# A change to a kernel

A Trainium2 kernel in raw Bass. Each change is traced through the code before it is run; then its result is given, and at the end why.

## The inputs

From the reference program:

~~~python
kernel_name = 'mk_sandwich_d2_jaxref_r8_96af5b'
~~~

The reference program's inputs, by name, type and shape:

~~~text
L0_attn_hidden_states: float32 [2, 512, 512]
L0_attn_in_proj_w: float32 [10304, 512]
L0_attn_conv_weight: float32 [6144, 4]
L0_attn_conv_bias: float32 [6144]
L0_attn_dt_bias: float32 [64]
L0_attn_A_log: float32 [64]
L0_attn_D: float32 [64]
L0_attn_norm_weight: float32 [4096]
L0_attn_out_proj_w: float32 [512, 4096]
L0_ffn_gate_t: int32 [1792, 512]
L0_ffn_up_t: int32 [1792, 512]
L0_ffn_down_t: int32 [512, 1792]
L0_ffn_gate_s: float32 [1792]
L0_ffn_up_s: float32 [1792]
L0_ffn_down_s: float32 [512]
L1_attn_Wq: float32 [512, 512]
L1_attn_bq: float32 [512]
L1_attn_Wk: float32 [512, 512]
L1_attn_bk: float32 [512]
L1_attn_Wv: float32 [512, 512]
L1_attn_bv: float32 [512]
L1_attn_Wo: float32 [512, 512]
L1_attn_bo: float32 [512]
L1_ffn_gate_w: float32 [512, 8]
L1_ffn_expert_w: float32 [8, 512, 512]
~~~

## The kernel

This version passes the check below. Parts that the changes do not touch are left out, as marked.

~~~python
import numpy as np
import concourse.bass as bass
from concourse import mybir
from concourse.alu_op_type import AluOpType as ALU
from contextlib import ExitStack
F32 = mybir.dt.float32
F32R = mybir.dt.float32r
BF16 = mybir.dt.bfloat16
I32 = mybir.dt.int32
U32 = mybir.dt.uint32
ACT = mybir.ActivationFunctionType
AX = mybir.AxisListType.X
P = 128
DM = 512
KT = DM // P
NB, L = 2, 512
NT = NB * L // P
CH = L // P
# ... lines 19 to 31 left out
NE = 8
# ... lines 33 to 37 left out
class Count:
    def __init__(self, sem):
        self.sem, self.n = sem, 0
    def inc(self, instruction):
        self.n += 1
        instruction.then_inc(self.sem, 1)
        return self.n
def program(nc, hidden, w_conv, w_gate, w_dt, conv_w, conv_b, dt_bias, A_log, Dskip, norm_w, w_out,
            ff_gu, ff_dn, gate_s, up_s, down_s, wq, wk, bqk, wv, bv, wo, bo, gate_w, expert_w, out):
    ctx = ExitStack()
    with ctx:
# ... lines 49 to 52 left out
        banks = ctx.enter_context(nc.psum_tensor("banks", [P, 8, 512], F32))
        def bk(i):
            return banks[:, i, :]
# ... lines 56 to 71 left out
        after = sb("after", [P, P], F32R)
# ... lines 73 to 170 left out
        rw = sc("rw", [P, KT, NE])
        which = sc("which", [P, NE])
        tilesat = sc("tilesat", [P, NE])
        earlier = sc("earlier", [P, NE, NE])
# ... lines 175 to 201 left out
        lg8 = sd("lg8", [P, NT, NE])
        topi = sd("topi", [P, NT, NE], U32)
# ... lines 204 to 228 left out
        dt_ps, dve_step, dt_act, dt_cum = sem("dt_ps"), sem("dve_step"), sem("dt_act"), sem("dt_cum")
# ... lines 230 to 253 left out
        lg_ps, ch_ready, rank_ps, place_ready, list_ps, list_ready = (sem(s) for s in (
            "lg_ps", "ch_ready", "rank_ps", "place_ready", "list_ps", "list_ready"))
        ew_in = [sem(f"ew_in{n}") for n in range(4)]
        e_hi, e_lo_pool, e_lo_dve = sem("e_hi"), sem("e_lo_pool"), sem("e_lo_dve")
# ... lines 258 to 264 left out
        xnT = yb
# ... lines 266 to 301 left out
            return eng.tensor_tensor(o, full, high.bitcast(F32), ALU.subtract)
        def hid_part(t, q):
            return t[:, q % 2, q // 2 * L:(q // 2 + 1) * L]
        def conv_tiles(s, last):
            if s in (0, 1, 2):
                return (CT + 2 * s, CT + 2 * s + 1)
            if s in (4, 5, 6) and not last:
                return (NB * CT + 2 * (s - 4), NB * CT + 2 * (s - 4) + 1)
            return ()
        CONV_BANKS = (0, 2)
        def gate_of(s, last):
            if s == 0:
                return 0, KT - 1
            if s <= KT:
                return 1, s - 1
            return (0, s - KT - 1) if s < NT and not last else None
        def gate_kept(b, j):
            return sg[:, j, :, :] if b else sg[:, :, j, :]
        def gate_at(i):
            b, t = i // CH % NB, i % CH
            return sg[:, :, t, :] if b else sg[:, t, :, :]
        def kt(ap):
            return ap.rearrange("p (k t) -> p k t", k=KT)
        def at_least(eng, s, n):
            if not isinstance(n, int) or n > 0:
                eng.wait_ge(s, n)
        def conv_made(g, s, last):
            return NB * CT * g + CT + sum(len(conv_tiles(r, last)) for r in range(s))
        def entered(g, i):
            return (CH - 1) * NB * g + (CH - 1) * (i // CH)
        QUADS = AT * NB * 2
        UNITS = 8 * QUADS
        A_AHEAD, B_AHEAD, O_BACK = 6, 10, 12
        def unit(n):
            return n // 8, n % 8 // 2, n % 2
        def scores(n):
            qi = unit(n)[1]
            kw = (qi + 1) * P
            if qi < 2:
                return bk(2 * (n % 2))[:, 0:2 * kw].rearrange("p (j k) -> p j k", j=2)
            return banks[:, 2 * (n % 2):2 * (n % 2) + 2, 0:kw]
        def heads_of(quad):
            b, t, u = quad // 8, quad // 2 % AT, quad % 2
            return b, t * HT + 4 * u
        def pieces(n):
            m, s = n // 16, n % 16
            for w, at in ((0, (0, 1, 2, 3)), (1, (5, 6, 7, 8))):
                if s in at and m + 1 < AT * NB:
                    return m + 1, w, at.index(s)
            return None
        def out_step(n):
            for i, at in enumerate((8 * 8 + 10, 8 * 10 + 10, 8 * 12 + 10, 8 * 14 + 1)):
                if at <= n < at + 5:
                    return i, n - at
            return None, None
        def norm_step(n):
            for i, at in enumerate((8 * 10 + 4, 8 * 12 + 4, 8 * 14 + 4 - 1, 8 * 14 + 8)):
# ... lines 359 to 369 stand in the diff
            for k in range(KT):
                nc.scalar.copy(ewh[:, e, k, :], eraw[e][:, k, :]).then_inc(e_hi, 1)
        def expert_low(eng, e, k):
            eng.wait_ge(e_hi, KT * E_ORDER.index(e) + k + 1)
            return low(eng, ewl[:, e, k, :], eraw[e][:, k, :], ewh[:, e, k, :])
        SEL = 9 + 4 + 1
        def q_stacked(quad):
            return 16 * 6 * (quad // 2 + 1)
        def k_stacked(quad):
            return 16 * 12 * (quad // 2 + 1)
        def group_steps(eng, step):
            for s in range(NT):
                step(0, s, True, False)
            with eng.Fori(1, G - 1) as g:
                for s in range(NT):
                    step(g, s, False, False)
            for s in range(NT + 2):
                step(G - 1, s, False, True)
        def heads(row):
            return cur[:, row, :].unsqueeze(2).to_broadcast([P, HG, HP])
        @block.sync
        def _(sp):
            for i in range(NT):
                sp.dma_start(x[:, i, :], hidden[i * P:(i + 1) * P, :]).then_inc(x_in, 16)
            sp.dma_start(wdt[:, :, :], w_dt).then_inc(wdt_in, 16)
            sp.dma_start(bcast[:, 0, :], dt_bias.partition_broadcast(P)).then_inc(small_in, 16)
            sp.dma_start(bcast[:, 1, :], A_log.partition_broadcast(P)).then_inc(small_in, 16)
            sp.dma_start(skip_in, Dskip.partition_broadcast(P)).then_inc(small_in, 16)
            sp.dma_start(par[:, :, 0:CT * KC], conv_w).then_inc(small_in, 16)
            sp.dma_start(par[:, :, CT * KC:CT * KC + CT], conv_b).then_inc(small_in, 16)
            sp.dma_start(par[:, :, CT * KC + CT:], norm_w).then_inc(small_in, 16)
            sp.dma_start(conv_stage(0), w_conv[0]).then_inc(wc_in, 16)
            norm_wait(sp, 0, "xn", NT)
            sp.dma_start(gate_stage, w_gate[0]).then_inc(wg_in, 16)
            halves = grownT.rearrange("(g k u) t -> u g k t", k=KT, u=2)
            def grown_load(g, i):
                at_least(sp, yo_used, entered(g, i) + i % CH - 1)
                for u in range(2):
                    sp.dma_start(grown[HP * u:HP * u + HP, :, :],
                                 halves[u][bass.ds(g, 1), :, i * P:(i + 1) * P].rearrange("g k t -> (g k) t").partition_broadcast(HP)
                                 ).then_inc(grown_in, 16)
            sp.wait_ge(dt_act, 7)
            sp.dma_start(grownT.rearrange("h (b t) -> h b t", b=NB), xtok[0:H, :, :]).then_inc(small_in, 16)
            sp.wait_ge(wg_lo, KT)
            sp.dma_start(out_stage, w_out[0]).then_inc(wo_in, 16)
            sp.wait_ge(small_in, 16 * 7)
            with sp.Fori(0, G - 1) as g:
                grown_load(g, 1)
                grown_load(g, 2)
                sp.wait_ge(wo_lo, KT * g + KT)
                sp.dma_start(conv_stage(1), w_conv[bass.ds(g + 1, 1)]).then_inc(wc_in, 16)
                grown_load(g, 3)
                sp.wait_ge(wc_lo, 2 * g + KT + 2)
                sp.wait_ge(wc_lo2, g + 1)
                sp.dma_start(gate_stage, w_gate[bass.ds(g + 1, 1)]).then_inc(wg_in, 16)
                grown_load(g, 5)
                sp.wait_ge(wg_lo, KT * g + 2 * KT)
# ... lines 427 to 455 left out
            if STAGES >= 3:
# ... lines 457 to 462 left out
                sp.dma_start(rw[:, :, :], gate_w).then_inc(wide_in, 16)
# ... lines 464 to 518 left out
        def norm_round(q, n, start=0):
# ... lines 520 to 522 left out
            if q and n < NT:
                tile_done(nc.vector, q, n)
                d.inc(nc.vector.bn_stats(stats[:, 0, n, :], entering(q, n)))
                moments.append((0, n))
            i = n - lag
            if q < STAGES and start <= i < NT:
                nc.vector.wait_ge(x_in, 16 * NT) if q == 0 else norm_wait(nc.vector, q, "x", i + 1)
                d.inc(nc.vector.bn_stats(stats[:, 1, i, :], x[:, i, :]))
# ... lines 531 to 542 left out
            if moments:
                nc.vector.wait_ge(d.sem, at)
                for w, i in moments:
                    at = d.inc(nc.vector.bn_aggr(mv[:, w, i, :], stats[:, w, i, :]))
# ... lines 547 to 550 left out
        ROUNDS = NT + 3
# ... lines 552 to 598 left out
        def _(pool):
# ... lines 600 to 681 left out
            for n in range(NT - 1, ROUNDS):
                norm_pool(1, n)
            if STAGES >= 2:
                norm_wait(pool, 1, "tr", NT)
                pool.memset(acc[:, :, :], 0.0).then_inc(consts, 1)
                if STAGES >= 3:
                    c = Count(sel_ready)
                    def made(instruction):
                        c.inc(instruction)
# ... lines 691 to 710 left out
                        pool.wait_ge(aw_hi, k + 1)
                        low(pool, awl[:, k, :], awr[:, k, :], awh[:, k, :]).then_inc(aw_lo, 1)
                    for w in range(2):
                        pool.wait_ge(aq_hi, w + 1)
                        low(pool, aql[:, w, :, :], aqr[:, w, :, :], aqh[:, w, :, :]).then_inc(aq_lo, 1)
                for n in range(-2, ROUNDS):
                    if n >= 0:
                        norm_pool(2, n)
                    i = n + 2
                    if i < NT:
                        pool.wait_ge(down_added, 4 + NT * (FP - 1) + i + 1)
                        pool.tensor_tensor(acc[:, i, :], acc[:, i, :], dsb[:, :], ALU.mult).then_inc(f_scaled, 1)
            if STAGES >= 3:
                pool.memset(v[:, :, AH * VW:], 0.0).then_inc(sel_ready, 1)
                pool.memset(v[:, :, 0:AH * VW].rearrange("p n (h d) -> p n h d", h=AH)[:, :, :, HD:], 1.0).then_inc(sel_ready, 1)
                pool.wait_ge(sel_ready, SEL + 2)
                pool.memset(qs[3 * 32:P, :, :, :].bitcast(F32), 0.0).then_inc(sel_ready, 1)
                def padded(quad):
                    if quad >= 2:
                        pool.wait_ge(s_ready, 8 * (quad - 1))
                    for p2 in range(2):
                        for r, part in enumerate((qh, qh, ql)):
                            for j in range(2):
                                row, at = 32 * (2 * (quad % 2) + p2) + HD * j, 32 * r + HD * j
                                pool.dma_start(kz[at:at + HD, quad % 2, p2, j, :].bitcast(F32),
                                               part[row:row + HD, quad // 2 % 2, 1, :].bitcast(F32)).then_inc(k_in[quad % 2], 16)
                def weights_low(m):
                    for w in range(2):
                        pool.wait_ge(aq_hi, 2 * m + w + 1)
                        low(pool, aql[:, w, :, :], aqr[:, w, :, :], aqh[:, w, :, :]).then_inc(aq_lo, 1)
                def early_norm(i):
                    norm_wait(pool, 3, "var0", i + 1)
                    pool.tensor_tensor(rs[:, 0, i:i + 1], ve[:, 0, i:i + 1], mhalf[:, 0:1], ALU.pow).then_inc(nsem["rstd0"], 1)
                    norm_wait(pool, 3, "out", i + 1)
                    pool.tensor_tensor(x[:, i, :], x[:, i, :], acc[:, i, :], ALU.add).then_inc(nsem["x"], 1)
                    norm_wait(pool, 3, "var1", i + 1)
                    pool.tensor_tensor(rs[:, 1, i:i + 1], ve[:, 1, i:i + 1], mhalf[:, 0:1], ALU.pow).then_inc(nsem["rstd1"], 1)
                pool.wait_ge(qk_l, 2)
                padded(0)
                pool.wait_ge(sel_ready, SEL + 3)
                weights_low(1)
                for k in range(KT):
                    pool.wait_ge(aw_hi, KT + k + 1)
                    low(pool, awl[:, k, :], awr[:, k, :], awh[:, k, :]).then_inc(aw_lo, 1)
                padded(1)
                for m in range(1, AT * NB):
                    pool.wait_ge(qk_l, 2 * m + 2)
                    padded(2 * m)
                    if m + 1 < AT * NB:
                        weights_low(m + 1)
                    padded(2 * m + 1)
                    if m >= AT + 1:
                        early_norm(m - AT - 1)
                early_norm(CH - 1)
                lows = [(e, k) for e in POOL_LOWS for k in range(KT)]
                for e, k in lows[:KT]:
# ... lines 767 to 775 stand in the diff
                    pool.indirect_dma_start(xg[:, j % GATHERED, :], None, xnd[:, :], bass.IndirectOffsetOnAxis(
                        ap=row_from[:, j:j + 1].bitcast(U32), axis=0)).then_inc(rows_in[j % 4], 16)
                def scatter(j):
                    pool.wait_ge(yb_out, j + 1)
                    if j >= 2:
                        pool.wait_ge(yd_out[j % 2], 16 * (j // 2))
                    pool.indirect_dma_start(yd[:, :], bass.IndirectOffsetOnAxis(ap=row_to[:, j:j + 1].bitcast(U32), axis=0),
                                            yb[:, j % 4, :], None).then_inc(yd_out[j % 2], 16)
                pool.wait_ge(xn_out, 16 * NT)
                pool.wait_ge(list_ready, 2)
                for j in range(GATHERED):
                    gather(j)
                pool.wait_ge(list_ready, 3)
                for j in range(SLOT_TILES):
                    if j + GATHERED < SLOT_TILES:
                        pool.wait_ge(xg_tr, j + 1)
                        gather(j + GATHERED)
                    scatter(j)
                for n in range(ROUNDS):
                    norm_pool(4, n)
        @block.scalar
        def _(act):
            for i in range(NT):
                norm_high(0, i)
                if i == KT - 1:
                    act.wait_ge(wdt_in, 16)
                    nc.scalar.copy(wdth, wdt).then_inc(wdt_hi, 1)
                    act.wait_ge(wc_in, 16)
                if i >= KT - 1 and i < 2 * KT - 1:
                    k = i - KT + 1
                    nc.scalar.copy(wch[:, k, :], conv_stage(0)[:, k, :]).then_inc(wc_hi, 1)
            def first_tap(n, q):
                act.wait_ge(h_ready, n + 1)
                if not (isinstance(n, int) and n < 2):
                    act.wait_ge(xbc_ready, n - 1)
                nc.scalar.activation(tap[:, q % 2, :], bk(CONV_BANKS[q % 2]), ACT.Identity,
                                     bias=parg[:, CT * KC + q:CT * KC + q + 1],
                                     scale=parg[:, KC * q + KC - 1:KC * q + KC]).then_inc(tap0, 1)
            def tanh(n, q):
                act.wait_ge(taps, 3 * n + 3)
                if not (isinstance(n, int) and n < 1):
                    act.wait_ge(xbc_ready, n)
                nc.scalar.activation(th[:, :], tap[:, q % 2, :], ACT.Tanh).then_inc(tanh_ready, 1)
            def gate_tanh(n, bank):
                act.wait_ge(gate_ready, n)
                at_least(act, gate_used, n - 1)
                nc.scalar.activation(gt, bk(bank), ACT.Tanh, scale=0.5).then_inc(tg_ready, 1)
            def weights_high(f):
                act.wait_ge(gu_in, 16 * f + 16)
                for k in range(KT):
                    nc.scalar.copy(gu[:, k, :, :, :], gur[:, k, :, :, :]).then_inc(gu_cast, 1)
            def step(g, s, first, last):
                n0 = NB * CT * g
                tiles = conv_tiles(s, last)
                gate = gate_of(s, last)
                i = s - 2
                if s == 4 and tiles:
# ... lines 833 to 866 left out
                if tiles:
                    first_tap(n0 + tiles[0], tiles[0] % CT)
                    tanh(n0 + tiles[0], tiles[0] % CT)
# ... lines 870 to 874 left out
                if tiles:
                    first_tap(n0 + tiles[1], tiles[1] % CT)
# ... lines 877 to 881 left out
                if tiles:
                    tanh(n0 + tiles[1], tiles[1] % CT)
# ... lines 884 to 912 left out
            act.wait_ge(dve_step, 3)
# ... lines 914 to 975 left out
            if STAGES >= 3:
# ... lines 977 to 1031 left out
                for i in range(CH, TURN_AT[-1] + 1):
# ... lines 1033 to 1038 left out
                    if i in TURN_AT:
                        j = TURN_AT.index(i)
                        norm_wait(act, 3, "tr", j + 1)
                        if j >= 2:
                            act.wait_ge(lg_ps, j - 1)
                        nc.scalar.copy(xnT[:, j % 2, :], bk(2 + j % 2)).then_inc(nsem["hi"], 1)
# ... lines 1045 to 1062 left out
        def _(dve):
# ... lines 1064 to 1093 left out
            d = Count(dve_step)
            def chain(ins):
                d.inc(ins)
                dve.wait_ge(dve_step, d.n)
# ... lines 1098 to 1130 left out
            def step(g, s, first, last):
                n0 = NB * CT * g
                tiles = conv_tiles(s, last)
# ... lines 1134 to 1160 left out
                if s < NT:
                    if s > 0 and not tiles:
# ... lines 1163 to 1167 left out
                if making and (tiles or s == NT):
                    entered_part()
                if tiles:
                    convolve(n0 + tiles[0], tiles[0] % CT)
# ... lines 1172 to 1197 left out
                if tiles:
                    silu(n0 + tiles[0], tiles[0] % CT, tiles[0] // CT % NB)
                    convolve(n0 + tiles[1], tiles[1] % CT)
# ... lines 1201 to 1204 left out
                if tiles:
                    silu(n0 + tiles[1], tiles[1] % CT, tiles[1] // CT % NB)
# ... lines 1207 to 1228 left out
            if STAGES >= 2:
# ... lines 1230 to 1285 left out
                def lows(m, w):
# ... lines 1287 to 1289 left out
                def between(n):
                    if n >= 6:
                        values(n - 6)
                    if n == NT + 2:
                        lows(0, 0)
                norm_vector(2, 3, between)
                lows(0, 1)
                for i in range(NT - 2, NT):
                    values(i)
            if STAGES >= 3:
                def early_moments(w, i, tile):
                    d = norm_steps
                    at = d.inc(nc.vector.bn_stats(stats[:, w, i, :], tile))
                    dve.wait_ge(d.sem, at)
                    at = d.inc(nc.vector.bn_aggr(mv[:, w, i, :], stats[:, w, i, :]))
# ... lines 1305 to 1307 left out
                for n in range(UNITS + O_BACK - 7):
# ... lines 1309 to 1321 left out
                        dve.wait_ge(pv_ps, 2 * quad + 2)
                        if quad:
                            dve.wait_ge(o_tr, quad)
                        nc.vector.tensor_copy(osb[:, :], bk(6)).then_inc(o_out, 1)
                    if n % 8 == O_BACK % 8 and quad >= 0:
                        b, ch = heads_of(quad)
                        back = bk(6).rearrange("p (c h d) -> p c h d", c=CH, h=4)
                        dve.wait_ge(o_tr, quad + 1)
                        if quad:
                            dve.wait_ge(att_ready, quad)
                        nc.vector.reciprocal(prec[:, :, :], back[:, :, :, HD]).then_inc(prec_ready, 1)
                        dve.wait_ge(prec_ready, quad + 1)
                        nc.vector.tensor_tensor(
                            att[:, b * CH:(b + 1) * CH, HD * ch:HD * (ch + 4)].rearrange("p c (h d) -> p c h d", h=4),
                            back[:, :, :, 0:HD],
                            prec[:, :, :].unsqueeze(3).to_broadcast([P, CH, 4, HD]), ALU.mult).then_inc(att_ready, 1)
                    piece = pieces(n) if n < UNITS else None
                    if piece:
                        m, w, part = piece
                        if part == KT - 1:
                            lows(m, w)
                    i, step = out_step(n)
                    if step == 1:
                        dve.wait_ge(at_hi, i + 1)
                        low(nc.vector, attEl[:, :], bk(7), attEh[:, :]).then_inc(at_lo, 1)
                    if step == 4:
                        dve.wait_ge(wide_in, 32)
                        dve.wait_ge(ao_ps, i + 1)
                        nc.vector.tensor_tensor(acc[:, i, :], bk(7), abo[:, :], ALU.add).then_inc(ao_ready, 1)
                    i, step = norm_step(n)
                    if step == 0:
                        tile_done(dve, 3, i)
                        early_moments(0, i, acc[:, i, :])
                    if step == 1:
                        norm_wait(dve, 3, "rstd0", i + 1)
                        nc.vector.tensor_scalar(acc[:, i, :], acc[:, i, :], mv[:, 0, i, 0:1], rs[:, 0, i:i + 1],
                                                ALU.subtract, ALU.mult).then_inc(nsem["out"], 1)
                    if step == 2:
                        norm_wait(dve, 3, "x", i + 1)
                        early_moments(1, i, x[:, i, :])
                    if step == 3:
                        norm_wait(dve, 3, "rstd1", i + 1)
                        nc.vector.tensor_scalar(acc[:, i, :], x[:, i, :], mv[:, 1, i, 0:1], rs[:, 1, i:i + 1],
                                                ALU.subtract, ALU.mult).then_inc(nsem["xn"], 1)
                for i in range(CH, NT + 1):
                    if i < NT:
                        dve.wait_ge(at_hi, i + 1)
                        low(nc.vector, attTl[:, i % 2, :], bk(i % 2), attTh[:, i % 2, :]).then_inc(at_lo, 1)
                    if i > CH:
                        dve.wait_ge(ao_ps, i)
                        nc.vector.tensor_tensor(acc[:, i - 1, :], bk(6 + (i - 1) % 2), abo[:, :], ALU.add).then_inc(ao_ready, 1)
                        norm_round(3, i - 1, CH)
                for n in range(NT, ROUNDS):
                    norm_round(3, n, CH)
                def spread(t, shape, axis):
                    return t.unsqueeze(axis).to_broadcast([P] + shape)
                dve.wait_ge(sel_ready, SEL)
# ... lines 1379 to 1390 stand in the diff
                picks = oh[:, :, :, :].rearrange("p i c e -> p (i c) e")
                chain(nc.vector.tensor_tensor(picks, spread(which[:, :], [NT * TOP, NE], 1), spread(flat, [NT * TOP, NE], 2),
                                              ALU.is_equal))
                nc.vector.tensor_tensor(chosen[:, :, :], oh[:, :, 0, :], oh[:, :, 1, :], ALU.add).then_inc(ch_ready, 1)
                dve.wait_ge(ch_ready, 1)
                nc.vector.tensor_reduce(number[:, :], chosen[:, :, :].rearrange("p i e -> p e i"), AX, ALU.add).then_inc(ch_ready, 1)
                dve.wait_ge(rank_ps, 1)
                chain(nc.vector.tensor_tensor(full[:, 0, :, :], spread(bk(6)[:, 0:NE], [NE, NE], 2), spread(tilesat[:, :], [NE, NE], 1),
                                              ALU.is_gt))
                chain(nc.vector.tensor_reduce(counts[:, 0, :], full[:, 0, :, :], AX, ALU.add))
                chain(nc.vector.tensor_tensor(full[:, 1, :, :], spread(counts[:, 0, :], [NE, NE], 1), earlier[:, :, :], ALU.mult))
                chain(nc.vector.tensor_reduce(counts[:, 1, :], full[:, 1, :, :], AX, ALU.add))
                dve.wait_ge(rank_ps, 2)
                chain(nc.vector.tensor_tensor(ranked, bk(5)[:, 0:NT * NE].rearrange("p (i e) -> p i e", e=NE),
                                              spread(counts[:, 1, :], [NT, NE], 1), ALU.add))
                chain(nc.vector.tensor_tensor(oh[:, :, :, :], oh[:, :, :, :], ranked.unsqueeze(2).to_broadcast([P, NT, TOP, NE]), ALU.mult))
                chain(nc.vector.tensor_reduce(slotf[:, :], picks, AX, ALU.add))
                chain(nc.vector.tensor_scalar(sloti[:, 0, :], slotf[:, :], -1.0, None, ALU.add))
                d.inc(nc.vector.tensor_scalar(sloti[:, 1, :], sloti[:, 0, :], 7, None, ALU.logical_shift_right))
                chain(nc.vector.tensor_scalar(sloti[:, 2, :], sloti[:, 0, :], P - 1, None, ALU.bitwise_and))
                d.inc(nc.vector.tensor_copy(tilef[:, :], sloti[:, 1, :]))
                chain(nc.vector.tensor_copy(lanef[:, :], sloti[:, 2, :]))
                chain(nc.vector.tensor_tensor(intile[:, :, :], spread(tilef[:, :], [NT * TOP, SLOT_TILES], 2),
                                              spread(tileno[:, :], [NT * TOP, SLOT_TILES], 1), ALU.is_equal))
                nc.vector.tensor_scalar(entry[:, :, 0, :], intile[:, :, :], lane[:, 0:1], None, ALU.mult)
                nc.vector.tensor_tensor(entry[:, :, 1, :], intile[:, :, :],
                                        spread(block1[:, :, :].rearrange("p i c -> p (i c)"), [NT * TOP, SLOT_TILES], 2), ALU.mult)
                for n in range(NT * TOP):
                    nc.vector.tensor_scalar(places[:, n, :], lanes[:, :], lanef[:, n:n + 1], None, ALU.is_equal).then_inc(place_ready, 1)
                chain(nc.vector.tensor_tensor(upon[:, :, :], spread(counts[:, 1, :], [SLOT_TILES, NE], 1),
                                              spread(tilerow[:, :], [SLOT_TILES, NE], 2), ALU.is_le))
                chain(nc.vector.tensor_reduce(lt[:, 0, :], upon[:, :, :], AX, ALU.add))
                nc.vector.tensor_scalar(expert_of[:, 0:SLOT_TILES], lt[:, 0, :], -1.0, None, ALU.add).then_inc(list_ready, 1)
                dve.wait_ge(list_ps, 1)
                chain(nc.vector.tensor_copy(listed[:, :, :], bk(7)[:, 0:2 * SLOT_TILES].rearrange("p (a j) -> p a j", a=2)))
                chain(nc.vector.scalar_tensor_tensor(lt[:, 1, :], listed[:, 1, :], float(P), listed[:, 0, :], ALU.mult, ALU.add))
                chain(nc.vector.tensor_scalar(lti[:, :], lt[:, 1, :], float(-P), None, ALU.add))
                nc.vector.tensor_scalar(row_from[:, :], lti[:, :], NB * L - 1, None, ALU.bitwise_and).then_inc(list_ready, 1)
                chain(nc.vector.tensor_scalar(lt[:, 2, :], lt[:, 1, :], 0.0, None, ALU.is_equal))
# ... lines 1430 to 1436 stand in the diff
                nc.vector.tensor_tensor(rt[:, 0, :], lg8[:, :, 1], lg8[:, :, 0], ALU.subtract).then_inc(r_dve, 1)
                for j in range(SLOT_TILES):
                    dve.wait_ge(xg_hi, j + 1)
                    low(nc.vector, xgT[:, j % 2, 1, :], bk(j % 2), xgT[:, j % 2, 0, :]).then_inc(xg_lo, 1)
                    if j == 0:
                        dve.wait_ge(r_act, 1)
                        nc.vector.tensor_scalar(rt[:, 3, :], rt[:, 1, :], 1.0, None, ALU.add).then_inc(r_dve, 1)
                        dve.wait_ge(r_dve, 2)
                        nc.vector.reciprocal(rt[:, 2, :], rt[:, 3, :]).then_inc(r_dve, 1)
                        dve.wait_ge(r_dve, 3)
                        nc.vector.tensor_tensor(rt[:, 3, :], rt[:, 2, :], rt[:, 1, :], ALU.mult).then_inc(r_dve, 1)
                    if 1 <= j <= KT:
                        expert_low(dve, NE - 1, j - 1).then_inc(e_lo_dve, 1)
                dve.wait_ge(r_dve, 4)
                dve.wait_ge(yx_ps, SLOT_TILES)
                for i in range(NT):
                    for c in range(TOP):
                        nc.vector.tensor_scalar(share[:, i, c, :], ident[:, :], rt[:, 2 + c, i:i + 1], None,
                                                ALU.mult).then_inc(share_ready, 1)
                for i in range(NT):
                    norm_round(4, i)
                norm_vector(4, NT)
        @block.tensor
        def _(pe):
            mat = nc.tensor.matmul
            pe.wait_ge(consts, 6)
            norm_tensor(0)
            norm_wait(pe, 0, "lo", NT)
            pe.wait_ge(wdt_lo, 1)
            def convolved(n, q, b):
                ch, tok = slice(q * P, (q + 1) * P), slice(b * L, (b + 1) * L)
                products(bk(CONV_BANKS[q % 2]), [(wch[:, k, ch], wcl[:, k, ch], xTh[:, k, tok], xTl[:, k, tok])
                                                 for k in range(KT)]).then_inc(h_ready, 1)
            def gated(b, j, bank):
                ch, tok = slice(j * P, (j + 1) * P), slice(b * L, (b + 1) * L)
                products(bk(bank), [(wgh[:, k, ch], wgl[:, k, ch], xTh[:, k, tok], xTl[:, k, tok])
                                    for k in range(KT)]).then_inc(gate_ready, 1)
            def half(f, q, first):
                b, ft = q // 2, q % 2
                tok = slice(b * L, (b + 1) * L)
                if not (first and q < 2):
                    pe.wait_ge(hid_f, 4 * f + q - 1)
                for w, done in ((0, gate_ps), (1, up_ps)):
                    for k in range(KT):
                        for part in (xTh, xTl):
                            m = mat(bk(2 * w + ft), gu[:, k, ft, w, :], part[:, k, tok],
                                    start=(k == 0 and part is xTh), stop=(k == KT - 1 and part is xTl))
                    m.then_inc(done, 1)
            def step(g, s, first, last):
                n0 = NB * CT * g
                tiles = conv_tiles(s, last)
                gate = gate_of(s, last)
                if s < NT:
                    tok = slice(s * P, (s + 1) * P)
                    if s % CH == 0:
                        pe.wait_ge(xbc_ready, n0 + CT * (s // CH + 1))
                    if not (first and s == 0):
# ... lines 1494 to 1501 left out
                    mat(bk(5)[:, 0:P], xbc[:, JB, tok], xbc[:, JC, tok], start=True, stop=True).then_inc(gb_ready, 1)
# ... lines 1503 to 1506 left out
                    for w in range(2):
                        for part in range(2):
                            m = mat(bk(2 + w), after[:, :],
# ... lines 1510 to 1512 left out
                if tiles:
# ... lines 1514 to 1518 left out
                    convolved(n0 + tiles[0], tiles[0] % CT, tiles[0] // CT % NB)
                if not (first and s < 2):
# ... lines 1521 to 1525 left out
                    mat(bk(4)[:, 0:1], ysq[:, 0, :], ones[:, 0:1], start=True, stop=True).then_inc(ss_ps, 1)
# ... lines 1527 to 1530 left out
                if not (first and s == 0) and s <= NT:
# ... lines 1532 to 1534 left out
                    if c > 0:
                        pe.wait_ge(state_ready, m0 + c)
                        for j in range(KT):
                            m = mat(bk(6)[:, j * P:(j + 1) * P], state[:, j * P:(j + 1) * P], xbc[:, JC, tok], start=True, stop=True)
# ... lines 1539 to 1542 left out
                    for h in range(HG):
                        m = mat(bk(7)[h % 2 * HP:h % 2 * HP + HP, h // 2 * P:(h // 2 + 1) * P], dtx[:, h * HP:(h + 1) * HP],
                                em[:, i % 2, h, :], start=True, stop=True)
                    m.then_inc(yi_ready, 1)
                    if c < CH - 1:
# ... lines 1548 to 1552 left out
                        mat(bk(6), btok[:, i % 2, :], xdec[:, :], start=True, stop=True).then_inc(st_ready, 1)
                if tiles:
                    pe.wait_ge(m_ready, NT * g + s + 1)
                    convolved(n0 + tiles[1], tiles[1] % CT, tiles[1] // CT % NB)
                if gate:
                    if s == 5:
                        pe.wait_ge(wg_lo, KT * g + 2 * KT)
                    if tiles:
                        pe.wait_ge(taps, 3 * (n0 + tiles[0]) + 3)
# ... lines 1562 to 1590 left out
            pe.wait_ge(dve_step, 9)
            for n, mask in enumerate((after[:, :].bitcast(F32), ones[:, :])):
                mat(bk(3 + n), mask, per[:, 0:NT, :].rearrange("p c h -> p (c h)"), start=True, stop=True).then_inc(dt_cum, 1)
            for b in range(NB):
                for c in range(CH):
                    m = mat(bk(5 + b)[0:H, c * P:(c + 1) * P], per[:, b * CH + c, :], upto[:, :], start=True, stop=True)
# ... lines 1597 to 1606 left out
            if STAGES >= 2:
                def down(f, b):
                    pe.wait_ge(hid_ready, 4 * f + 2 * b + 2)
                    for i in range(b * CH, (b + 1) * CH):
                        pe.wait_ge(down_added, NT * f + i + 1)
                        for k in range(2):
                            for part in (hidh, hidl):
                                m = mat(bk(4 + i % 4), part[:, k, i * P:(i + 1) * P], dn[:, k, :],
# ... lines 1615 to 1652 left out
            if STAGES >= 3:
# ... lines 1654 to 1685 left out
                def weighted(quad, hf):
# ... lines 1687 to 1692 left out
                    for c in range(2 * hf + 2):
                        lo = max(c - 2 * hf, 0)
                        for h in range(4):
                            rows = slice(32 * h, 32 * h + 32)
                            m = mat(bk(6)[rows, (2 * hf + lo) * P:(2 * hf + 2) * P].rearrange("p (c q) -> p c q", q=P),
# ... lines 1698 to 1702 left out
                for n in range(UNITS + O_BACK - 7):
                    if n < UNITS:
# ... lines 1705 to 1711 left out
                        for heads in ((0, 2),) if qi < 2 else ((0, 1), (1, 2)):
                            o, many = scores(n)[:, heads[0]:heads[1], :], heads[1] - heads[0]
                            mat(o, qs[:, quad % 2, p2, qi * P:kw], kz[:, quad % 2, p2, heads[0]:heads[1], 0:kw], start=True, stop=False)
                            m = mat(o[:, :, kw - P:kw], identb[:, :], future[:, :].unsqueeze(1).to_broadcast([P, many, P]),
                                    start=False, stop=True)
                        m.then_inc(s_ready, 1)
                    w = n - 2
                    if 0 <= w < UNITS:
                        pe.wait_ge(exp_ready, w + 1)
                        for j in range(2):
                            if w:
                                pe.wait_ge((pt_a, pt_v)[j], w)
                            for c in range(unit(w)[1] + 1):
                                m = pe.transpose(bk(4 + j)[:, c * P:(c + 1) * P], prob[:, w % 2, j, c * P:(c + 1) * P], ident[:, :])
                            m.then_inc(pt_ps, 1)
                    quad = n // 8
                    if n % 8 == A_AHEAD and quad < QUADS:
                        weighted(quad, 0)
                    quad = n // 8 - 1
                    if n % 8 == B_AHEAD % 8 and quad >= 0:
                        weighted(quad, 1)
                    if n % 8 == O_BACK % 8 and quad >= 0:
                        pe.wait_ge(o_out, quad + 1)
                        for c in range(CH):
                            m = pe.transpose(bk(6)[:, c * P:(c + 1) * P], osb[:, c * P:(c + 1) * P], ident[:, :])
                        m.then_inc(o_tr, 1)
                    piece = pieces(n) if n < UNITS else None
                    if piece:
                        project(*piece)
                    i, step = out_step(n)
                    if step == 0:
                        pe.wait_ge(att_ready, QUADS // 2)
                        pe.wait_ge(qk_l, 2 * (n // 16) + (4 if n // 16 + 1 < AT * NB else 2))
                        at_least(pe, ao_ready, i)
                        for k in range(KT):
                            m = pe.transpose(bk(7)[:, k * P:(k + 1) * P], att[:, i, k * P:(k + 1) * P], ident[:, :])
                        m.then_inc(at_ps, 1)
                    if step in (2, 3):
                        pe.wait_ge(at_lo, i + 1)
                        pe.wait_ge(aw_lo, 2 * KT)
                        m = products(bk(7), [(attEh[:, k * P:(k + 1) * P], attEl[:, k * P:(k + 1) * P], awh[:, k, :], awl[:, k, :])
                                             for k in (2 * step - 4, 2 * step - 3)], first=step == 2, last=step == 3)
                        if step == 3:
                            m.then_inc(ao_ps, 1)
                for i in range(CH, LOGITS_AT[-1] + 1):
                    if i < NT:
                        if i == CH:
                            pe.wait_ge(att_ready, QUADS)
                        if i >= CH + 2:
                            pe.wait_ge(at_lo, i - 1)
                        for k in range(KT):
                            m = pe.transpose(bk(i % 2)[:, k * P:(k + 1) * P], att[:, i, k * P:(k + 1) * P], ident[:, :])
                        m.then_inc(at_ps, 1)
                    if CH < i <= NT:
                        j = i - 1
                        pe.wait_ge(at_lo, j + 1)
                        pe.wait_ge(ao_ready, max(j - 1, CH))
                        cols = [slice(k * P, (k + 1) * P) for k in range(KT)]
                        products(bk(6 + j % 2), [(attTh[:, j % 2, c], attTl[:, j % 2, c], awh[:, k, :], awl[:, k, :])
                                                 for k, c in enumerate(cols)]).then_inc(ao_ps, 1)
                    if i in LOGITS_AT:
                        j = LOGITS_AT.index(i)
                        if j == 0:
# ... lines 1775 to 1781 stand in the diff
                        j = TURN_AT.index(i)
                        norm_wait(pe, 3, "xn", j + 1)
                        if j >= 2:
                            norm_wait(pe, 3, "hi", j - 1)
                        for k in range(KT):
                            m = pe.transpose(bk(2 + j % 2)[:, k * P:(k + 1) * P], acc[:, j, k * P:(k + 1) * P], ident[:, :])
                        m.then_inc(nsem["tr"], 1)
                pe.wait_ge(ch_ready, 2)
                pe.wait_ge(ao_ready, NT)
                mat(bk(6)[:, 0:NE], ones[:, :], number[:, :], start=True, stop=True).then_inc(rank_ps, 1)
                mat(bk(5)[:, 0:NT * NE], upto[:, :], chosen[:, :, :].rearrange("p i e -> p (i e)"), start=True, stop=False)
                for i in range(NT - 1):
                    m = mat(bk(5)[:, NE * (i + 1):NT * NE].rearrange("p (i e) -> p i e", e=NE), ones[:, :],
                            chosen[:, i, :].unsqueeze(1).to_broadcast([P, NT - 1 - i, NE]), start=False, stop=(i == NT - 2))
                m.then_inc(rank_ps, 1)
                for n in range(NT * TOP):
                    pe.wait_ge(place_ready, n + 1)
                    m = mat(bk(7)[:, 0:2 * SLOT_TILES], places[:, n, :], entry[:, n, :, :].rearrange("p a j -> p (a j)"),
                            start=(n == 0), stop=(n == NT * TOP - 1))
                m.then_inc(list_ps, 1)
                pe.wait_ge(list_ready, 1)
                _, expert_at = nc.values_load_multi_w_load_instructions(
                    expert_of[0:1, 0:SLOT_TILES], engines=(mybir.EngineType.PE,), min_val=0, max_val=NE - 1,
                    skip_runtime_bounds_check_because="a count of 1 to 8 experts that begin at or before the tile, less 1")
                for j in range(SLOT_TILES + 1):
                    if j < SLOT_TILES:
                        pe.wait_ge(rows_in[j % 4], 16 * (j // 4 + 1))
                        if j >= 2:
                            pe.wait_ge(xg_lo, j - 1)
                        for k in range(KT):
                            m = pe.transpose(bk(j % 2)[:, k * P:(k + 1) * P], xg[:, j % GATHERED, k * P:(k + 1) * P], ident[:, :])
                        m.then_inc(xg_tr, 1)
                    i = j - 1
                    if i >= 0:
                        if i == 0:
                            pe.wait_ge(e_lo_pool, KT * len(POOL_LOWS))
                            pe.wait_ge(e_lo_dve, KT * len(DVE_LOWS))
                        if i == NB * L // P:
                            pe.wait_ge(e_lo_dve, KT * len(DVE_LOWS) + KT)
                        pe.wait_ge(xg_lo, i + 1)
                        if i >= 2:
                            pe.wait_ge(yb_out, i - 1)
                        wh, wl = (t[:, bass.ds(expert_at[i], 1), :, :].rearrange("p e k c -> p (e k) c") for t in (ewh, ewl))
                        products(bk(2 + i % 2), [(xgT[:, i % 2, 0, k * P:(k + 1) * P], xgT[:, i % 2, 1, k * P:(k + 1) * P],
                                                  wh[:, k, :], wl[:, k, :]) for k in range(KT)]).then_inc(yx_ps, 1)
                pe.wait_ge(yb_out, SLOT_TILES)
                for i in range(NT):
                    pe.wait_ge(share_ready, TOP * (i + 1))
                    mates_there(pe, i)
                    for c in range(TOP):
                        m = mat(bk(i), share[:, i, c, :], mates[:, i, c, :], start=(c == 0), stop=(c == TOP - 1))
                    m.then_inc(mixed, 1)
def kernel(**inputs):
    from concourse.bacc import Bacc
    from concourse.bass_utils import run_bass_kernel_spmd
    a = {k: np.asarray(v) for k, v in inputs.items()}
    def rows(w):
# ... lines 1839 to 1883 left out
~~~

## The check

Each version is built for the chip and then run in the instruction-level simulator with its race detector on. The run must end, and the outputs must be finite and agree with the reference within bounds. A version can fail by a data race, a semaphore race, a deadlock, NaN or inf, wrong values, a read of memory that it has not written, or a refusal by the build. The simulator fills memory that was never written with NaN and refuses most reads of bytes that still belong to an earlier tile. The race detector takes semaphore waits and drains, with what follows from them, as order. Queue order serves between TensorE's matmuls and transposes, except in the row-tile case below; on another engine it does not order a compute instruction's write after an earlier compute instruction's read, whatever the distance. It also counts as data races, when nothing orders them, two engines on one PSUM bank and 32-partition quadrant, reads included; two matmuls from different row tiles of one tiling mode into one bank and quadrant; and two Pool instructions in which different Q7 cores both read or both write the same 16 partitions, the cores being counted from each operand's start partition. A wait on an engine's compute instruction covers its earlier compute instructions. Most reads of SBUF or PSUM bytes last written under another tensor's name are refused, padding included.

## Change 1, to the kernel above

~~~diff
--- before.py
+++ after.py
@@ -359,11 +359,13 @@
                 if n in (at, at + 2, at + 4, at + 6):
                     return i, (n - at) // 2
             return None, None
+        def logits_of(i):
+            return bk(4)[:, NE * i:NE * i + NE] if i < NT - 1 else bk(5)[:, 0:NE]
         TURN_AT = (4, 5, 6, 7, 9, 10, 11, 12)
         LOGITS_AT = (5, 6, 7, 8, 10, 11, 12, 13)
         EARLY, LATE = (2, 3, 4, 5, 6), (0, 1)
         E_ORDER = EARLY + LATE + (NE - 1,)
-        POOL_LOWS, DVE_LOWS = (2, 3, 4, 5, 6), (0, 1)
+        POOL_LOWS, DVE_LOWS = (2, 3), (4, 5, 6, 0, 1)
         def expert_high(e):
             n = E_ORDER.index(e)
             nc.scalar.wait_ge(ew_in[n % 4], 16 * (n // 4) + 16)
@@ -767,9 +769,8 @@
                     expert_low(pool, e, k).then_inc(e_lo_pool, 1)
                 for n in range(CH, ROUNDS):
                     norm_pool(3, n, CH)
-                    expert_low(pool, *lows[n - CH + KT]).then_inc(e_lo_pool, 1)
-                for e, k in lows[KT + ROUNDS - CH:]:
-                    expert_low(pool, e, k).then_inc(e_lo_pool, 1)
+                    if n < 2 * CH:
+                        expert_low(pool, *lows[n - CH + KT]).then_inc(e_lo_pool, 1)
                 def gather(j):
                     if j >= 4:
                         pool.wait_ge(rows_in[j % 4], 16 * (j // 4))
@@ -1379,12 +1380,16 @@
                 chain(nc.vector.tensor_tensor(earlier[:, :, :], spread(which[:, :], [NE, NE], 1), spread(which[:, :], [NE, NE], 2),
                                               ALU.is_lt))
                 chain(nc.vector.tensor_scalar(earlier[:, :, :], earlier[:, :, :], float(P), None, ALU.mult))
-                dve.wait_ge(lg_ps, NT)
-                for i in range(NT):
-                    d.inc(nc.vector.max(lg8[:, i, :], bk(4)[:, NE * i:NE * i + NE]))
-                dve.wait_ge(dve_step, d.n)
-                for i in range(NT):
-                    d.inc(nc.vector.max_index(topi[:, i, :], lg8[:, i, :], bk(4)[:, NE * i:NE * i + NE]))
+                for e in DVE_LOWS[:3]:
+                    for k in range(KT):
+                        expert_low(dve, e, k).then_inc(e_lo_dve, 1)
+                for tiles in (range(NT - 1), range(NT - 1, NT)):
+                    dve.wait_ge(lg_ps, tiles[-1] + 1)
+                    for i in tiles:
+                        d.inc(nc.vector.max(lg8[:, i, :], logits_of(i)))
+                    dve.wait_ge(dve_step, d.n)
+                    for i in tiles:
+                        d.inc(nc.vector.max_index(topi[:, i, :], lg8[:, i, :], logits_of(i)))
                 dve.wait_ge(dve_step, d.n)
                 chain(nc.vector.tensor_copy(topf[:, :, :], topi[:, :, 0:TOP]))
                 flat = topf[:, :, :].rearrange("p i c -> p (i c)")
@@ -1430,7 +1435,7 @@
                 chain(nc.vector.tensor_tensor(lt[:, 3, :], lt[:, 2, :], unused[:, :], ALU.mult))
                 chain(nc.vector.tensor_tensor(lt[:, 2, :], lt[:, 1, :], lt[:, 3, :], ALU.add))
                 nc.vector.tensor_scalar(row_to[:, :], lt[:, 2, :], float(-P), None, ALU.add).then_inc(list_ready, 1)
-                for e in DVE_LOWS:
+                for e in DVE_LOWS[3:]:
                     for k in range(KT):
                         expert_low(dve, e, k).then_inc(e_lo_dve, 1)
             if STAGES >= 4:
@@ -1775,7 +1780,7 @@
                             pe.wait_ge(wide_in, 32)
                         norm_wait(pe, 3, "hi", j + 1)
                         for k in range(KT):
-                            m = mat(bk(4)[:, NE * j:NE * j + NE], xnT[:, j % 2, k * P:(k + 1) * P], rw[:, k, :],
+                            m = mat(logits_of(j), xnT[:, j % 2, k * P:(k + 1) * P], rw[:, k, :],
                                     start=(k == 0), stop=(k == KT - 1))
                         m.then_inc(lg_ps, 1)
                     if i in TURN_AT:
~~~

### Trace

1. The diff, hunk by hunk.
   - Hunk 1 adds `logits_of(i)`: bank 4 columns 8i..8i+8 for i<7, bank 5 columns 0..8 for i=7. `POOL_LOWS` becomes (2,3) and `DVE_LOWS` becomes (4,5,6,0,1).
   - Hunk 2 guards the Pool's in-loop `expert_low` by `n < 2*CH` and drops the trailing loop.
   - Hunk 3 adds 12 `expert_low` on Vector before the logits, and splits max/max_index into tiles 0..6 and tile 7.
   - Hunk 4 has the late loop take `DVE_LOWS[3:]` = (0,1).
   - Hunk 5 has the logits matmul write `logits_of(j)`.

2. Constants. P=128, NB=2, L=512, so NT=8, CH=4, KT=4, NE=8, ROUNDS=11. `LOGITS_AT` is (5,6,7,8,10,11,12,13), `TURN_AT` (4,5,6,7,9,10,11,12).

3. Pool count. `lows` has 2*4=8 entries. The first loop does `lows[:KT]`, entries 0..3. The norm loop runs n=4..10; the guard passes n=4,5,6,7, indices n-4+4 = 4,5,6,7. All eight are done, with no index beyond 7. `e_lo_pool` reaches 8. The tensor wait is `KT * len(POOL_LOWS)` = 8. Equal.

4. Vector count. Early 3*4=12, late 2*4=8, total 20 = `KT * len(DVE_LOWS)`. Then expert 7 at j=1..4 adds 4: 24, matching the wait at i==8 of 20+4. The wait for 20 at i=0 (j=1) comes after the late loop, which precedes the j loop on Vector, so all 20 are issued without dependence on the products. However, `e_lo_dve` could be met by other increments? Increments are all in Vector order, so value 20 means the first twenty.

5. `expert_low` waits `e_hi >= KT*E_ORDER.index(e)+k+1`. `E_ORDER` = (2,3,4,5,6,0,1,7), unchanged. Expert 4 index 2: 9..12; 5: 13..16; 6: 17..20. So before the logits' max, Vector waits for `e_hi` up to 20. Can Scalar reach 20 without something Vector does after that? `expert_high(e)` waits `ew_in[n % 4]` at 16*(n//4)+16. Index 4 (expert 6) needs `ew_in[0]` at 32, a second load in that slot. Whether the destination is reused: `eraw[e]` is indexed by e, and the load's own waits lie in omitted lines 464-518. In the old code Pool did entries 4..6 in the norm loop and after it, before gathering; Scalar's `expert_high` calls for EARLY are called in left-out lines 1033-1062.

6. Question: does Scalar call `expert_high` for EARLY before or after it needs something from Vector after the new point? The names EARLY and LATE suggest EARLY goes inside or before the `range(CH, TURN_AT[-1]+1)` loop. Scalar's softmax r_act depends on `r_dve` 1, after Vector's max and list work. LATE, like EARLY, waits on `ew_in` slots. Old Pool: lows KT..KT+6 in the norm_pool(3,n) rounds, i.e. entries 4..10: expert 3, then expert 4 k=0..2, needed by norm_pool progress up to n=10, so `e_hi` had to reach 11 while the norm rounds were unfinished; those rounds feed the logits. The rest, entries 11..19, came after. So experts 5 and 6 high were required only before gathering. If Scalar cast expert 6 after a wait on Vector's list work, a cycle would arise; the printed lines show no such wait in Scalar before r_act.

7. Are `eraw` slots refilled by something that waits on the low reads? `eraw[e]` for LATE or expert 7 may alias earlier buffers, and the load must then wait for the last reads of those buffers. Those waits, if any, are in omitted sync lines 464-518 and are not in the diff. If a load waited on `e_lo_pool` for a value above 8, it would never be met. The tensor waits are written through `len(POOL_LOWS)`, suggesting symbolic counts; the omitted lines decide, so no verdict rests here. The same holds for `ewl`'s storage, now written by Vector rather than Pool for experts 4..6: Pool formerly wrote them after norm_pool(3) work. Vector's point is after `norm_round(3)` up to n=10 and after `sel_ready`; its ao_ps waits up to i=8 cover the Tensor reads of attention.

8. Bank 5 as logits. Earlier users of bank 5: Tensor transposes `bk(4 + j)` of prob, evacuated by Scalar/Vector under pt_a/pt_v. Those banks are both 4 and 5 and the logits already overwrite bank 4. Readers of bank 5: which engine reads j=1? The semaphore is `(pt_a, pt_v)[j]`, so j=0 by Scalar (a), j=1 by Vector (v). Logit 7 is written at i=13. Before that Tensor has waited `at_lo >= j+1` and `ao_ready`, Vector increments after the attention loop; semaphore on later Vector instructions covers earlier ones. Closed.

9. Bank 5 later: rank matmul writes `bk(5)[:, 0:64]` with start=True after `ch_ready` 2, which Vector increments after max_index of tile 7 was completed (`dve_step` waited). Vector reads are done. Closed. The start flag on logit 7 clears bits in bank 5 only; the group is complete in itself.

10. Bank conflicts between Vector and Tensor. First trip: `lg_ps >= 7`: logits 0..6 done, Vector reads bank 4 with max and max_index. Tensor concurrently writes logit 7 in bank 5: a different bank. Tensor's other work at i=12,13: i=12 transposes tile 7 to bank 3. No bank 4. After logit 7 the next bank is 6. Closed; this is what the split buys. Vector reads bank 5 only after `lg_ps >= 8`. `lg8` and `topi` rows are disjoint per tile.

11. Does max_index of a tile follow its max? `dve_step` at d.n is waited in each trip. After the second trip's max_index the remaining `dve.wait_ge(dve_step, d.n)` stays. `dve_step` has one incrementing engine. Fine.

12. Deadlock across xnT: Scalar's copy j waits `lg_ps >= j-1`, Tensor only. Vector's new lows stall on `e_hi`, Scalar, which waits on `nsem["tr"]` from Tensor, which waits `"xn"`. For the late tiles xn comes from Vector's norm_round(3); Vector's rounds end before the lows. Pool's norms precede. No printed cycle.

13. Shared-port and legality: `low` is a tensor_tensor subtract, used on Vector for experts 0,1,7 before. Each Vector low reads `ewh` after e_hi and writes `ewl`, disjoint per (e,k). Tensor waits 20 and 8. Closed.

14. Weighing. Counts match at 8, 20 and 24, and the riskiest new access, Vector's reading of bank 4 beside logit 7, is closed by `i < NT - 1 else bk(5)` with `lg_ps >= 7`. What remains is an omitted wait on `e_lo_pool` in the loads, or omitted storage aliasing of `ewl`. The forecast is a pass.

Verdict before the run: it passes the check (chance of passing: 80 in 100).

### Result

The version passed the check.

## Why change 1 passed

A near version failed with a data race:

~~~text
PsumBankConflict: PSUM bank conflict (core 0): PE WRITE(banks) and the earlier DVE READ(banks) both use PSUM bank 4, partitions 0-31, and nothing orders them: the earlier instruction is DVE instruction #1862 and engine PE is only synchronized with DVE instructions through #1841.
Prior Instruction I-6810 : DVE Max out=[dt.float32@lg8_set+48:[[64, 128], [1, 8]]] in=[dt.float32@banks_set+2096:[[4096, 128], [1, 8]]]  update:S[dve_step]++1
[cut]
~~~

From that version to this one:

~~~diff
--- before.py
+++ after.py
@@ -360,4 +360,6 @@
                     return i, (n - at) // 2
             return None, None
+        def logits_of(i):
+            return bk(4)[:, NE * i:NE * i + NE] if i < NT - 1 else bk(5)[:, 0:NE]
         TURN_AT = (4, 5, 6, 7, 9, 10, 11, 12)
         LOGITS_AT = (5, 6, 7, 8, 10, 11, 12, 13)
@@ -1385,8 +1387,8 @@
                     dve.wait_ge(lg_ps, tiles[-1] + 1)
                     for i in tiles:
-                        d.inc(nc.vector.max(lg8[:, i, :], bk(4)[:, NE * i:NE * i + NE]))
+                        d.inc(nc.vector.max(lg8[:, i, :], logits_of(i)))
                     dve.wait_ge(dve_step, d.n)
                     for i in tiles:
-                        d.inc(nc.vector.max_index(topi[:, i, :], lg8[:, i, :], bk(4)[:, NE * i:NE * i + NE]))
+                        d.inc(nc.vector.max_index(topi[:, i, :], lg8[:, i, :], logits_of(i)))
                 dve.wait_ge(dve_step, d.n)
                 chain(nc.vector.tensor_copy(topf[:, :, :], topi[:, :, 0:TOP]))
@@ -1779,5 +1781,5 @@
                         norm_wait(pe, 3, "hi", j + 1)
                         for k in range(KT):
-                            m = mat(bk(4)[:, NE * j:NE * j + NE], xnT[:, j % 2, k * P:(k + 1) * P], rw[:, k, :],
+                            m = mat(logits_of(j), xnT[:, j % 2, k * P:(k + 1) * P], rw[:, k, :],
                                     start=(k == 0), stop=(k == KT - 1))
                         m.then_inc(lg_ps, 1)
~~~

The place most likely to break is PSUM bank 4 while the top-2 search is split. After `dve.wait_ge(lg_ps, tiles[-1] + 1)` with value 7, Vector runs `max` and `max_index` on tiles 0 to 6. TensorE then still has logit 7 to write, and its printed waits there (`norm_wait(pe, 3, "hi", j + 1)`, the `wide_in` wait at j=0) do not wait for those Vector reads.

`logits_of` keeps it right: `if i < NT - 1 else bk(5)[:, 0:NE]` puts logit 7 in bank 5, so the two engines use different banks. Vector reads bank 5 only after `lg_ps` reaches 8. The later rank matmuls into bank 5 follow `pe.wait_ge(ch_ready, 2)`, which Vector raises after the last `max_index`.

The near version left logit 7 in `bk(4)`. Its message names a PE write and a DVE `Max` read on bank 4, partitions 0-31, with PE synchronized only through DVE #1841 while the read is #1862. The `Max` output at `lg8_set+48` fits tile 6, not the last. The rule, one bank and quadrant for two engines at once, is in the message and in the Trainium skill's PSUM page, which counts disjoint columns as colliding too.

On a chip. No chip run of this version is shown, and a pass in the simulator leaves that open.

The trace in hindsight. Step 10 decided it: logit 7 goes to bank 5 while Vector reads bank 4. The counts 8, 20 and 24 in steps 3 and 4 recount correctly. Step 5's "entries 4..6" are experts 4 to 6, entries 8 to 19: in the old code entries 4 to 10 ran in the norm loop and 11 to 19 after it. Step 6 is false at "`e_hi` had to reach 11 while the norm rounds were unfinished": the low of entry 10, which waits for 11, came after `norm_pool(3, n)` with n=10, the last round, so only 10 was needed before that round. Step 8 assigns banks 4 and 5 to Scalar and Vector from semaphore names, a guess; its close still rests on later printed waits. Steps 5, 6, 7 and 12 leaned on left-out lines about loads, `ewl` storage and Scalar's order; for the check, the pass settles those doubts.

To carry over. When a batch of PSUM reads is split so that it starts before the producer's last write, check that the remaining write goes to another bank (or quadrant) than the early reads, or waits for them, since disjoint columns of one bank still conflict.
